# A change to a kernel

A Trainium2 kernel in raw Bass. Each change is traced through the code before it is run; then its result is given, and at the end why.

## The inputs

From the reference program:

~~~python
kernel_name = 'mk_xattn_ffn_d4_seqx_r8_194e41'
~~~

The reference program's inputs, by name, type and shape:

~~~text
x: float32 [64, 128, 128]
ctx_1024: float32 [64, 120, 128]
fside_BxSxS2_0: float32 [64, 128, 120]
mask_Bx1xSxS2_ik1: int32 [64, 1, 128, 120]
mask_BxSxS2_bk1: bool [64, 128, 120]
L0_xattn_Wq: float32 [128, 128]
L0_xattn_bq: float32 [128]
L0_xattn_Wk: float32 [128, 128]
L0_xattn_bk: float32 [128]
L0_xattn_Wv: float32 [128, 128]
L0_xattn_bv: float32 [128]
L0_xattn_Wo: float32 [128, 128]
L0_xattn_bo: float32 [128]
L0_xattn_distance_scaling: float32 []
L0_ffn_weight: float32 [128, 128]
L1_xattn_W_q: float32 [128, 128]
L1_xattn_b_q: float32 [128]
L1_xattn_W_k: float32 [128, 128]
L1_xattn_b_k: float32 [128]
L1_xattn_W_v: float32 [128, 128]
L1_xattn_b_v: float32 [128]
L1_xattn_W_o: float32 [128, 128]
L1_xattn_b_o: float32 [128]
L1_ffn_w1: float32 [512, 128]
L1_ffn_conv_w: float32 [512, 1, 3]
L1_ffn_conv_b: float32 [512]
L1_ffn_w2: float32 [128, 512]
L2_xattn_Wq: float32 [128, 128]
L2_xattn_Wk: float32 [128, 128]
L2_xattn_Wv: float32 [128, 128]
L2_xattn_Wo: float32 [128, 128]
L2_xattn_bo: float32 [128]
L2_ffn_W1: float32 [8, 128, 512]
L2_ffn_b1: float32 [8, 512]
L2_ffn_W2: float32 [8, 512, 128]
L2_ffn_b2: float32 [8, 128]
L3_xattn_Wq: float32 [128, 128]
L3_xattn_bq: float32 [128]
L3_xattn_Wk: float32 [128, 128]
L3_xattn_bk: float32 [128]
L3_xattn_Wv: float32 [128, 128]
L3_xattn_bv: float32 [128]
L3_ffn_ln1_weight: float32 [128]
L3_ffn_ln1_bias: float32 [128]
L3_ffn_ln2_weight: float32 [128]
L3_ffn_ln2_bias: float32 [128]
L3_ffn_qkv_weight: float32 [256, 128]
L3_ffn_proj_weight: float32 [128, 128]
L3_ffn_router_weight: float32 [128, 8]
L3_ffn_moe_w1: float32 [8, 128, 512]
L3_ffn_moe_w2: float32 [8, 512, 128]
~~~

## The kernel

This version passes the check below. Parts that the changes do not touch are left out, as marked.

~~~python
from contextlib import ExitStack
import numpy as np
import concourse.bass as bass
from concourse import mybir
F32 = mybir.dt.float32
BF16 = mybir.dt.bfloat16
F16 = mybir.dt.float16
I32 = mybir.dt.int32
U32 = mybir.dt.uint32
U8 = mybir.dt.uint8
ALU = mybir.AluOpType
ACT = mybir.ActivationFunctionType
AX = mybir.AxisListType
P = 128
NB = 64
NC = 120
NH = 16
DH = P // NH
HG = 4
NG = NH // HG
NE = 8
FF = 512
FC = FF // P
CAP = 2560
# ... lines 25 to 29 left out
NIN, NOUT = 4, 4
# ... lines 31 to 38 left out
def build(nc, d, out):
    with ExitStack() as ctx:
        def sb(name, shape, dt=F32):
            return ctx.enter_context(nc.sbuf_tensor(name, shape, dt))
        x = sb("x", [P, NB, P])
        h_all = sb("h_all", [P, NB, P])
        xw = sb("xw", [P, NB, ROW])
# ... lines 46 to 65 stand in the diff
        rows = sb("rows", [P, 2, P])
        stats = sb("stats", [P, NB, 6])
        rstd = sb("rstd", [P, NB])
        nmr = sb("nmr", [P, NB])
# ... lines 70 to 77 left out
        qk = sb("qk", [P, 4, FF])
        qs = qk[:, 0:2, 0:P]
        kblk = qk[:, 2:4, :]
        vpad = sb("vpad", [P, 2, HG, P])
        negmax = sb("negmax", [P, 2, NH])
        mparts = sb("mparts", [P, 2, P], BF16)
# ... lines 84 to 90 stand in the diff
        workb = ffb[:, 0, :].rearrange("p (a n) -> p a n", a=4)
        qT = ffb[:, 1, :].rearrange("p (a n) -> p a n", a=4)
        ff_flat = ffb[:, :, :].rearrange("p a n -> p (a n)")
        dist4 = ff_flat[:, 0:24 * NC].rearrange("p (b c n) -> p b c n", b=2, c=4)
# ... lines 95 to 99 left out
        nrm4, nT4, round4, scaled4 = (ex[:, k // 2, (k % 2) * 1024:(k % 2 + 1) * 1024]
# ... lines 101 to 116 left out
        zeros = xw[:, 4:8, :].rearrange("p a n -> p (a n)")[:, 0:4 * P]
# ... lines 118 to 120 left out
        hid = ex[:, :, :].rearrange("p a (c n) -> p a c n", c=FC)
        ra, rb, rc_, rd = (work[:, k, :].rearrange("p (s e) -> p s e", e=NE) for k in range(4))
        selbf = workb[:, 0, :]
        ps = ctx.enter_context(nc.psum_tensor("ps", [P, 8, 512], F32))
        a_ps = [ps[:, 0, :], ps[:, 1, :]]
# ... lines 126 to 132 stand in the diff
        b_dram = nc.dram_tensor("b_dram", [NB, P, 3 * NC], BF16, kind="Internal").ap()
        slots = nc.dram_tensor("slots", [NE * CAP, ROW], F32, kind="Internal").ap()
        z = nc.dram_tensor("z", [NZ, P], F32, kind="Internal").ap()
# ... lines 136 to 142 stand in the diff
        S = {n: ctx.enter_context(nc.semaphore(n)) for n in names}
        ATT = [0, 1, 2, 3, 4]
        USES = {n: ATT for n in names}
        USES.update({n: [0, 1, 2, 3] for n in ("xn_ready", "xbo_ready", "ctx_in0", "ctx_in1")})
        USES.update({n: [0, 1, 3] for n in ("bias_ready",)})
        USES.update({n: [1, 3] for n in ("bias_in0", "bias_in1")})
        USES.update({n: [0] for n in ("bln_ready", "biasf_ready", "bleft_ready", "bias2_ready", "bias3_ready", "b_out0", "b4_in0")})
        USES.update({n: [3] for n in ("eps_ready",)})
        USES.update({n: [4] for n in ("u_in0", "u_in1", "y_out0", "y_out1")})
        USES.update({n: [10, 11, 12, 13] for n in ("f_T", "f_xT")})
        USES.update({n: [11, 12, 13] for n in ("f_xn",)})
        USES.update({n: [10, 11] for n in ("f_mm", "f_q", "f_qT", "f_qTs", "f_out", "f_nrm", "f_o")})
        USES.update({n: [11] for n in ("f_act", "f_scale")})
        def nth(name, s, i, k=1, n=1):
            return (USES[name].index(s) * NB + i) * n + k
        def nth_dma(name, s, t):
            return 16 * (USES[name].index(s) * (NB // 2) + t + 1)
        def bc(ap, n):
            return ap.unsqueeze(1).to_broadcast([ap.shape[0], n, ap.shape[1]])
        def bl(ap, n):
            return ap.unsqueeze(2).to_broadcast([ap.shape[0], ap.shape[1], n])
        def high(ap):
            return ap.bitcast(BF16).rearrange("p (n two) -> p n two", two=2)[:, :, 1]
        def item(I, k):
            t, j = I
            return t + (j + k) // 2, (j + k) % 2
        def num(I):
            return 2 * I[0] + I[1]
        def at(tensor, i):
            if isinstance(i, int):
                return tensor[:, i, :]
            return tensor[:, bass.ds(i, 1), :].rearrange("p a n -> p (a n)")
# ... lines 175 to 194 left out
        def _(sp):
            sp.dma_start(cpack[:], d["cpack"]).then_inc(S["consts_in"], 16)
            sp.dma_start(h_all[:, 32:42, :], d["bpack"]).then_inc(S["consts_in"], 16)
            sp.dma_start(h_all[:, 42:42 + HG, :], d["selpack"]).then_inc(S["consts_in"], 16)
# ... lines 199 to 210 left out
            sp.dma_start(ex[0:3, 1, 0:FF], d["convb"].to_broadcast([3, FF])).then_inc(S["weights_in"], 16)
# ... lines 212 to 237 left out
            def attention(s):
                if s:
                    sp.wait_ge(S["stage_go"], GO[s])
                sp.dma_start(wm[:], d["wm"][s].rearrange("m p n -> p m n")).then_inc(S["stage_w_in"], 16)
                sp.dma_start(rows[:], d["rows"][s].unsqueeze(0).to_broadcast([P, 2, P])).then_inc(S["stage_w_in"], 16)
# ... lines 243 to 246 left out
                def bias_out(I):
                    t, j = I
                    sp.wait_ge(S["bias3_ready"], nth("bias3_ready", s, num(I)))
# ... lines 250 to 252 left out
                def bias_back(I, used):
                    t, j = I
                    if used:
                        sp.wait_ge(S["b_ready"], nth("b_ready", s, num(I) - 2))
# ... lines 257 to 268 left out
                def reload(I):
# ... lines 270 to 272 left out
                    if s in (1, 3):
                        sp.wait_ge(S["bias_ready"], nth("bias_ready", s, i))
# ... lines 275 to 287 left out
                def store_y(I):
                    sp.wait_ge(S["x_done"], nth("x_done", s, num(I)))
# ... lines 290 to 299 left out
            sp.dma_start(z.rearrange("(p a j) n -> p a (j n)", p=P, j=4),
                         zeros.unsqueeze(1).to_broadcast([P, NZ // P // 4, 4 * P])).then_inc(S["cleared"], 16)
# ... lines 302 to 309 left out
            sp.dma_start(rows[:], d["rows"][5].unsqueeze(0).to_broadcast([P, 2, P])).then_inc(S["stage_w_in"], 16)
# ... lines 311 to 317 left out
            sp.dma_start(rows[:], d["rows"][6].unsqueeze(0).to_broadcast([P, 2, P])).then_inc(S["stage_w_in"], 16)
# ... lines 319 to 342 left out
        def _(pe):
# ... lines 344 to 347 left out
            def attention(s):
                nk = nkeys(s)
# ... lines 350 to 355 left out
                def turn(I, first=False):
                    t, j = I
                    i = num(I)
                    if not first:
                        pe.wait_ge(S["q_ready"], nth("q_ready", s, i - 1))
                        pe.wait_ge(S["k_ready"], nth("k_ready", s, i - 1))
                    if s < 4:
                        pe.wait_ge(S["xn_ready"], nth("xn_ready", s, i))
                        pe.wait_ge(S[f"ctx_in{j}"], nth_dma("ctx_in0", s, t))
                    else:
                        pe.wait_ge(S[f"u_in{j}"], 2 * nth_dma("u_in0", s, t))
                    mm = pe.transpose(front[:, 0:P], xn[:, j, :], ident)
                    if s < 4:
                        mm = pe.transpose(front[:, P:P + NC], ctx_sb[:, j, :], ident[0:NC, 0:NC])
                    mm.then_inc(S["T_ready"], 1)
                def kv_src(j):
                    return xcT[:, j, 0:P] if s == 4 else xcT[:, j, P:P + NC]
                def project(I):
                    t, j = I
                    pe.wait_ge(S["xcT_ready"], nth("xcT_ready", s, num(I)))
                    pe.matmul(front[:, 0:P], wm[:, 0, :], xcT[:, j, 0:P], start=True, stop=True)
                    pe.matmul(front[:, P:P + nk], wm[:, 1, :], kv_src(j), start=True, stop=True
                              ).then_inc(S["proj_ready"], 1)
                def project_v(I):
                    t, j = I
                    pe.matmul(v_ps[0:nk, :], kv_src(j), wm[:, 2, :], start=True, stop=True
                              ).then_inc(S["vproj_ready"], 1)
                def scores_by_query(I, first, half):
                    t, j = I
                    i = num(I)
                    if half == 0:
                        pe.wait_ge(S["q_ready"], nth("q_ready", s, i))
                        pe.wait_ge(S["k_ready"], nth("k_ready", s, i))
                        if s in (1, 3):
                            pe.wait_ge(S["bias_ready"], nth("bias_ready", s, i))
                        if s == 0:
                            pe.wait_ge(S[f"b4_in{j}"], 4 * nth_dma("b4_in0", s, t))
                    if half or not first:
                        pe.wait_ge(S["max_ready"], nth("max_ready", s, i, 2 * half, NG))
                    pe.sem_inc(S["pe_step"], 1)
                    for m in range(4):
                        for c in range(2):
                            of = slice((2 * half + c) * 32, (2 * half + c) * 32 + 32)
                            pe.matmul(a_ps[c][32 * m:32 * m + 32, 0:HG * nk], identb[of, of], bc(bias4(j)[of, m, :], HG),
                                      start=True, stop=False, skip_group_check=True)
                    for c in range(2):
                        g = 2 * half + c
                        of = slice(g * 32, g * 32 + 32)
                        pe.matmul(a_ps[c][:, 0:HG * nk], high(qs[of, j, :]), high(kblk[of, j, 0:HG * nk]),
                                  start=False, stop=True, skip_group_check=True).then_inc(S["a_ready"], 1)
                def turn_max(I):
                    t, j = I
                    pe.wait_ge(S["mparts_ready"], nth("mparts_ready", s, num(I), 2, 2))
                    pe.transpose(mT_ps, mparts[:, j, :], identb[:]).then_inc(S["mT_out"], 1)
                def bank(g):
                    return b_ps[g // 2][0:nk, (g % 2) * 512:(g % 2) * 512 + 512]
                def scores_by_key(I, first):
                    t, j = I
                    i = num(I)
                    if not first:
                        pe.wait_ge(S["e_ready"], nth("e_ready", s, i - 1, 2, 2))
                    parts = 3 if s == 0 else 1
                    for part in range(parts):
                        for m in range(4):
                            for g in range(NG):
                                of = slice(g * 32, g * 32 + 32)
# ... lines 422 to 429 stand in the diff
                                      start=False, stop=False, skip_group_check=True)
                def less_max(I):
                    t, j = I
                    pe.wait_ge(S["mT_ready"], nth("mT_ready", s, num(I)))
                    for k in range(HG):
                        for g in range(NG):
                            of = slice(g * 32, g * 32 + 32)
# ... lines 437 to 501 stand in the diff
            def wait4(name, s, t, j, back_by=0):
                pe.wait_ge(S[name], nth(name, s, 4 * t + j - back_by))
            def hadamard_ffn():
                def four(name, I, k=3):
                    pe.wait_ge(S[name], nth(name, 10, 4 * num(I) + k))
                def turn(I, used):
                    if used:
                        four("f_xT", item(I, -1))
                    for k in range(4):
                        four("f_nrm", I, k)
                        pe.transpose(ps[:, 0, k * P:(k + 1) * P], nrm4[:, I[1], k, :], ident).then_inc(S["f_T"], 1)
# ... lines 513 to 545 left out
            def conv_ffn():
                def turn(I, used):
                    for k in range(2):
                        pair("f_xn", I, k)
                        if used and not k:
                            pair("f_xT", item(I, -1))
                        pe.transpose(ps[:, 6, k * P:(k + 1) * P], xn[:, 2 * I[1] + k, :], ident
                                     ).then_inc(S["f_T"], 1)
                def conv(I, used):
                    for k in range(2):
# ... lines 556 to 560 left out
                        for tap in range(3):
                            mm = pe.matmul(ps[:, j, :], xqT[:, j, tap:tap + P], wconv[:, tap, :],
                                           start=False, stop=tap == 2)
                        mm.then_inc(S["f_mm"], 1)
                def turn_hidden(I, used):
                    for k in range(2):
# ... lines 567 to 569 left out
                        for c in range(FC):
                            mm = pe.transpose(ps[:, 4, 256 * k + 64 * c:256 * k + 64 * c + 64].bitcast(BF16),
                                              workb[:, 2 * I[1] + k, c * P:(c + 1) * P], identb[:])
                        mm.then_inc(S["f_qT"], 1)
                def down(I, used):
                    for k in range(2):
# ... lines 576 to 578 left out
                        for c in range(FC):
                            mm = pe.matmul(ps[:, 5, k * P:(k + 1) * P], qT[:, 2 * I[1] + k, c * P:(c + 1) * P],
                                           w2q[:, c, :], start=c == 0, stop=c == FC - 1)
                        mm.then_inc(S["f_out"], 1)
# ... lines 583 to 593 left out
            def expert_ffn():
                def turn(t, bank):
                    for j in range(4):
                        wait4("f_xn", 12, t, j)
                        if bank is None:
                            wait4("f_xT", 12, t, j, 4)
                        elif not j:
                            wait4("f_xT", 12, t, 3, 4)
                        o = ps[:, j, 0:P] if bank is None else ps[:, bank, j * P:(j + 1) * P]
                        pe.transpose(o, xn[:, j, :], ident).then_inc(S["f_T"], 1)
# ... lines 604 to 622 left out
                def down(u):
# ... lines 624 to 626 left out
                    for c in range(FC):
                        pe.wait_ge(S["f_gelu"], u * FC + c + 1)
                        mm = pe.matmul(ps[:, 4 + u % 2, :], w2_sb[:, e, c, :], hid[:, u % 2, c, :],
                                       start=c == 0, stop=c == FC - 1)
                    mm.then_inc(S["f_down"], 1)
# ... lines 632 to 644 left out
            def moe():
# ... lines 646 to 651 left out
                def turn(g):
                    pe.wait_ge(S[f"slot_in{g % NIN}"], 16 * (g // NIN + 1))
                    if g >= 2:
                        pe.wait_ge(S["m_xg"], g - 1)
                    for j in range(4):
                        mm = pe.transpose(ps[:, 6 + g % 2, j * P:(j + 1) * P], slot_in[:, g % NIN, j, 0:P], ident)
                    mm.then_inc(S["m_T"], 1)
# ... lines 659 to 665 left out
                def down(g):
# ... lines 667 to 670 left out
                    for r in range(4):
                        for c in range(FC):
                            mm = pe.matmul(ps[:, 4 + g % 2, r * P:(r + 1) * P], hid[:, g % 2, c, r * P:(r + 1) * P],
                                           w2_sb[:, e, c, :], start=c == 0, stop=c == FC - 1)
                    mm.then_inc(S["f_down"], 1)
# ... lines 676 to 684 left out
            def turn_all_moe():
                for t in range(NB // 4):
                    for j in range(4):
                        wait4("f_xn", 13, t, j)
                        wait4("f_xT", 13, t, j, 4)
                        pe.transpose(ps[:, j, 0:P], at(xT_all, 4 * t + j), ident).then_inc(S["f_T"], 1)
# ... lines 691 to 704 left out
        def _(act):
# ... lines 706 to 708 left out
            def attention(s):
                nk = nkeys(s)
                def copy_turned(I):
# ... lines 712 to 714 left out
                    act.copy(xcT[:, j, 0:w], front[:, 0:w]).then_inc(S["xcT_ready"], 1)
                def scale_q(I):
                    t, j = I
                    act.wait_ge(S["proj_ready"], nth("proj_ready", s, num(I)))
                    act.activation(qs[:, j, :], front[:, 0:P], ACT.Identity, bias=qbias[:, s:s + 1],
                                   scale=QSCALE[s]).then_inc(S["q_ready"], 1)
                def copy_max(I):
# ... lines 722 to 727 stand in the diff
                    act.activation(ex[0:nk, j, c * 1024:(c + 1) * 1024], b_ps[c][0:nk, :], ACT.Exp
                                   ).then_inc(S["e_ready"], 1)
                def norm_in(I, wait=True):
# ... lines 731 to 735 left out
                    act.activation(xn[:, j, :], at(x, num(I)), ACT.Identity, bias=col(nmr, num(I)),
                                   scale=col(rstd, num(I))).then_inc(S["xn_ready"], 1)
                def body(I, has):
                    if has(1):
# ... lines 740 to 749 stand in the diff
                norm_in((0, 0), False)
                norm_in((0, 1), False)
                copy_turned((0, 0))
# ... lines 753 to 756 left out
            def turned(s, dst):
                def f(t):
                    for j in range(4):
                        act.wait_ge(S["f_T"], nth("f_T", s, 4 * t + j))
                        act.copy(dst(t, j), ps[:, j, 0:P]).then_inc(S["f_xT"], 1)
                return f
            def hadamard_ffn():
                def four(name, I, k=3):
                    act.wait_ge(S[name], nth(name, 10, 4 * num(I) + k))
                def body(I, has):
# ... lines 767 to 774 left out
                    if has(2):
                        far = item(I, 2)
# ... lines 777 to 779 left out
                        for k in range(4):
                            act.copy(nT4[:, far[1], k, :], ps[:, 0, k * P:(k + 1) * P]).then_inc(S["f_xT"], 1)
# ... lines 782 to 790 left out
            def conv_ffn():
# ... lines 792 to 800 left out
                def body(I, has):
                    if has(3):
                        norm(item(I, 3), has(1))
                    if has(1):
                        nxt = item(I, 1)
# ... lines 806 to 818 left out
                    if has(2):
                        far = item(I, 2)
# ... lines 821 to 828 left out
            def expert_ffn():
                act.wait_ge(S["stage_go"], GO[12])
                act.wait_ge(S["cleared"], 32)
                copy = turned(12, lambda t, j: at(xT_all, 4 * t + j))
                with act.Fori(0, NB // 8) as t:
                    copy(t)
                for u in range(2 * NE):
# ... lines 836 to 841 left out
                    if u < NE:
                        t = NB // 8 + u
                        act.wait_ge(S["f_T"], nth("f_T", 12, 4 * t + 3))
                        for j in range(4):
                            act.copy(at(xT_all, 4 * t + j), ps[:, 6, j * P:(j + 1) * P]).then_inc(S["f_xT"], 1)
            def hidden_in():
                def norm(dst, src, done):
                    with act.Fori(0, NB // 8) as t:
                        for j in range(8):
                            i = 8 * t + j
                            act.activation(at(dst, i), at(src, i), ACT.Identity, bias=col(nmr, i),
                                           scale=col(rstd, i)).then_inc(S[done], 1)
# ... lines 854 to 858 left out
            def moe():
                copy = turned(13, lambda t, j: work[:, j, 0:P])
# ... lines 861 to 910 left out
        def _(dve):
            chain = [0]
            def link(ins):
                chain[0] += 1
                ins.then_inc(S["dve_step"], 1)
                dve.wait_ge(S["dve_step"], chain[0])
            class Loop:
# ... lines 918 to 920 left out
                def turn(self, t):
                    self.t, self.k = t, 0
# ... lines 923 to 930 left out
            def finish_stats(n):
# ... lines 932 to 937 left out
                dve.tensor_tensor(t2[:], me, mo, ALU.add).then_inc(S["sq_in"], 1)
# ... lines 939 to 952 left out
            def all_stats(src, first, last):
                with dve.Fori(first // 8, last // 8) as t:
                    for j in range(8):
                        bn(8 * t + j, src).then_inc(S["dve_step"], 1)
                chain[0] += last - first
# ... lines 958 to 960 left out
            link(dve.tensor_copy(identb[:], cpack[:, 0:P]))
            dve.tensor_copy(causal4[:].rearrange("p a c n -> p (a c) n"), h_all[:, 32:40, :])
            dve.tensor_copy(trib[:], h_all[:, 40, :])
# ... lines 964 to 973 stand in the diff
            link(dve.scalar_tensor_tensor(dscale[:], dscale[:], -1.0, dscale[:], ALU.mult, ALU.min))
            for c in range(2):
                dve.wait_ge(S[f"x_in{c}"], 16)
# ... lines 977 to 979 left out
            dve.tensor_reduce(sm[:, 0:1], w1, AX.X, ALU.add, apply_absolute_value=True)
            dve.tensor_reduce(sm[:, 1:2], w2, AX.X, ALU.add, apply_absolute_value=True)
            link(dve.tensor_reduce(sm[:, 2:3], w0, AX.X, ALU.add, apply_absolute_value=True))
            link(dve.tensor_scalar(sm[:, 2:3], sm[:, 2:3], 1.0 / P, 1e-5, ALU.mult, ALU.max))
# ... lines 984 to 1007 left out
            def attention(s):
                nk = nkeys(s)
                def keys(I):
# ... lines 1011 to 1013 left out
                    dve.scalar_tensor_tensor(
                        kblk[:, j, 0:HG * nk].rearrange("p (a n) -> p a n", a=HG), bc(front[:, P:P + nk], HG),
                        cols[:, 2 * s + 1:2 * s + 2], bl(inmask, nk), ALU.add, ALU.mult
                    ).then_inc(S["k_ready"], 1)
# ... lines 1018 to 1028 stand in the diff
                    i = num(I)
                    for g in groups:
                        dve.wait_ge(S["a_ready"], nth("a_ready", s, i, g + 1, NG))
                        dve.tensor_reduce(negmax[:, j, HG * g:HG * g + HG],
                                          a_ps[g % 2][:, 0:HG * nk].rearrange("p (a n) -> p a n", a=HG),
                                          AX.X, ALU.max, negate=True).then_inc(S["max_ready"], 1)
                def max_parts(I):
                    t, j = I
                    i = num(I)
                    dve.wait_ge(S["max_ready"], nth("max_ready", s, i, NG, NG))
# ... lines 1039 to 1041 left out
                    if s == 3:
                        dve.tensor_scalar(hi, whole, -MASKED / 2, None, ALU.min).then_inc(S["mparts_ready"], 1)
                        dve.wait_ge(S["mparts_ready"], nth("mparts_ready", s, i, 1, 2))
                        dve.scalar_tensor_tensor(low, whole, -MASKED / 2, hi, ALU.min, ALU.subtract
                                                 ).then_inc(S["mparts_ready"], 1)
                    else:
                        dve.tensor_copy(hi, whole).then_inc(S["mparts_ready"], 1)
                        dve.wait_ge(S["mparts_ready"], nth("mparts_ready", s, i, 1, 2))
                        dve.tensor_tensor(low, whole, hi, ALU.subtract).then_inc(S["mparts_ready"], 1)
# ... lines 1051 to 1077 stand in the diff
                    i = num(I)
                    if s < 4:
                        dve.wait_ge(S["x_done"], nth("x_done", s, i))
# ... lines 1081 to 1092 stand in the diff
                        if s == 4 and has(-4):
# ... lines 1094 to 1105 stand in the diff
                if s < 4:
                    chain[0] += NB
                    dve.wait_ge(S["dve_step"], chain[0])
            def quantise(n, src, k0, hi, tmp, dst, mark, hold, out, dequant=False):
# ... lines 1110 to 1112 left out
                for j in range(n):
                    mark(dve.tensor_scalar(sc[:, k0 + j, 1:2], sc[:, k0 + j, 0:1], 1e-5, 1.0 / hi, ALU.max, ALU.mult))
# ... lines 1115 to 1166 left out
            def conv_ffn():
# ... lines 1168 to 1197 left out
                def add_out(I):
                    j = 2 * I[1]
                    for k in range(2):
# ... lines 1201 to 1203 left out
                        dve.scalar_tensor_tensor(at(x, i), ps[:, 5, k * P:(k + 1) * P], sc[:, j + k, 3:4],
                                                 at(x, i), ALU.mult, ALU.add).then_inc(S["f_o"], 1)
# ... lines 1206 to 1218 left out
            def expert_ffn():
# ... lines 1220 to 1238 left out
                for u in range(2 * NE):
# ... lines 1240 to 1243 left out
                    dve.tensor_scalar(h_all[:, half * 32:half * 32 + 32, e * 16:e * 16 + 16],
                                      ps[:, 4 + u % 2, :].rearrange("p (b n) -> p b n", n=16),
                                      b2c[:, e:e + 1], None, ALU.add).then_inc(S["f_acc"], 1)
# ... lines 1247 to 1271 left out
            def moe():
# ... lines 1273 to 1284 left out
                def body(I, has):
# ... lines 1286 to 1288 left out
                    dve.tensor_tensor(normed, normed, bc(rows[:, 0, :], 4), ALU.mult).then_inc(S["hn_scaled"], 1)
                    dve.wait_ge(S["hn_scaled"], i + 1)
                    dve.tensor_tensor(at4(xT_all, i), normed, bc(rows[:, 1, :], 4), ALU.add).then_inc(S["f_xn"], 4)
# ... lines 1292 to 1336 left out
                def turned(g):
# ... lines 1338 to 1351 left out
                    dve.tensor_tensor(less, less, first, ALU.mult).then_inc(S["m_pick"], 1)
                    dve.wait_ge(S["m_pick"], 5 * g + 4)
                    dve.tensor_tensor(part, less, c2, ALU.add).then_inc(S["m_pick"], 1)
                turned(0)
                turned(1)
                for g in range(NGR):
# ... lines 1358 to 1361 left out
                    dve.tensor_tensor(y_out[:, g % NOUT, :, :], ps[:, 4 + g % 2, :].rearrange("p (a n) -> p a n", a=4),
                                      bl(pick_c[:, g % NOUT, 1, :], P), ALU.mult).then_inc(S["m_y"], 1)
                for c in range(4):
                    dve.wait_ge(S[f"z_in{c}"], 32)
                    L = Loop(NB // 16, 1)
                    with dve.Fori(0, NB // 16) as t:
# ... lines 1368 to 1371 left out
                        dve.tensor_tensor(at4(x, i), at4(x, i), at4(xT_all, i), ALU.add).then_inc(S["x_final"], 1)
# ... lines 1373 to 1391 left out
        def _(pool):
            def settled():
                pool.sem_inc(S["pool_step"], 1)
            def attention(s):
                nk = nkeys(s)
                def bias(I, used):
# ... lines 1398 to 1401 left out
                    if s == 0:
# ... lines 1403 to 1406 left out
                        pool.tensor_tensor(biasf[:, j, :], at(logs, i), dscale[:, 0:1].to_broadcast([P, NC]), ALU.mult
                                           ).then_inc(S["biasf_ready"], 1)
                        pool.wait_ge(S["biasf_ready"], nth("biasf_ready", s, i))
                        settled()
                        pool.tensor_copy(bparts[:, j, 0, :], biasf[:, j, :]).then_inc(S["bias_ready"], 1)
                        pool.wait_ge(S["bias_ready"], nth("bias_ready", s, i))
                        pool.tensor_tensor(biasf[:, j, :], biasf[:, j, :], bparts[:, j, 0, :], ALU.subtract
                                           ).then_inc(S["bleft_ready"], 1)
                        pool.wait_ge(S["bleft_ready"], nth("bleft_ready", s, i))
                        settled()
                        pool.tensor_copy(bparts[:, j, 1, :], biasf[:, j, :]).then_inc(S["bias2_ready"], 1)
                        pool.wait_ge(S["bias2_ready"], nth("bias2_ready", s, i))
                        pool.tensor_tensor(bparts[:, j, 2, :], biasf[:, j, :], bparts[:, j, 1, :], ALU.subtract
                                           ).then_inc(S["bias3_ready"], 1)
                        return
                    if used:
                        pool.wait_ge(S["b_ready"], nth("b_ready", s, i - 2))
# ... lines 1424 to 1426 left out
                    pool.tensor_scalar(mask4[:, j, :, :].rearrange("p c n -> p (c n)"),
                                       raw[:, j, :, :].rearrange("p c n -> p (c n)"), 0.0, MASKED, ALU.is_equal, ALU.mult
                                       ).then_inc(S["bias_ready"], 1)
                def add_bo(I):
                    i = num(I)
                    if s < 3:
                        pool.wait_ge(S["xn_ready"], nth("xn_ready", s, i))
                        pool.tensor_tensor(at(x, i), at(x, i), rows[:, 1, :], ALU.add).then_inc(S["xbo_ready"], 1)
# ... lines 1435 to 1447 left out
            def expert_back():
                for half in range(2):
                    pool.wait_ge(S["f_acc"], NE * (half + 1))
                    with pool.Fori(half * NB // 8, (half + 1) * NB // 8) as t:
                        for j in range(4):
                            pool.wait_ge(S["f_back"], 4 * t + j + 1)
                            settled()
                            pool.tensor_copy(work[:, j, 0:P], at(h_all, 4 * t + j)).then_inc(S["f_cp"], 1)
            def add_hidden():
                with pool.Fori(0, NB // 4) as t:
                    pool.wait_ge(S["y_added"], t + 1)
                    for j in range(4):
                        i = 4 * t + j
                        pool.tensor_tensor(at(x, i), at(x, i), at(h_all, i), ALU.add).then_inc(S["x_added"], 1)
            def blanks():
                pool.wait_ge(S["stage_go"], GO[10])
                pool.memset(zeros, 0.0).then_inc(S["blank_ready"], 1)
# ... lines 1465 to 1497 left out
def kernel(**inputs):
# ... lines 1499 to 1502 left out
    eye = np.eye(P, dtype=f)
    had = np.array([[1.0]])
    while had.shape[0] < P:
        had = np.block([[had, had], [had, -had]])
    had = (had / np.sqrt(P)).astype(f)
    p = np.arange(P)
    groupmask = (p[:, None] // (HG * DH) == np.arange(NG)[None]).astype(f)
    inmask = (p[:, None] // DH % HG == np.arange(HG)[None]).astype(f)
    descend = np.broadcast_to(np.arange(NE, 0, -1, dtype=f), (P, NE))
# ... lines 1512 to 1519 stand in the diff
    turned = [np.tile(m.reshape(4, 32, P).transpose(1, 0, 2), (4, 1, 1)) for m in (causal2, causal4)]
    bpack = np.concatenate(turned + [tri[:, None, :], np.ones((P, 1, P), f)], axis=1)
    sel = ((p[:, None] % 32 < 2 * HG) & (p[:, None] % HG == np.arange(HG)[None])).astype(f)
    selpack = np.ascontiguousarray(np.broadcast_to(sel[:, :, None], (P, HG, P)))
    h = np.arange(P) // DH
    r = (h // 2) * 4 * DH
    e = np.arange(P) % DH
    qkv = a["L3_ffn_qkv_weight"]
    moe_q, moe_k, moe_v = qkv[r + (h % 2) * DH + e], qkv[r + 2 * DH + e], qkv[r + 3 * DH + e]
    z = np.zeros((P, P), f)
    wm = np.stack([np.stack([w.T for w in ws]) for ws in (
        [a["L0_xattn_W" + c] for c in "qkvo"],
        [a["L1_xattn_W_" + c] for c in "qkvo"],
        [a["L2_xattn_W" + c] for c in "qkvo"],
# ... lines 1534 to 1545 stand in the diff
        "cpack": cpack, "bpack": bpack, "selpack": selpack, "wm": wm, "cols": cols, "rows": rows,
        "dscale": a["L0_xattn_distance_scaling"].reshape(1, 1), "router": a["L3_ffn_router_weight"],
        "L0_w": a["L0_ffn_weight"], "w1T": a["L1_ffn_w1"].T,
        "w2T": a["L1_ffn_w2"].T.reshape(FC, P, P).transpose(1, 0, 2),
# ... lines 1550 to 1562 left out
~~~

## The check

Each version is built for the chip and then run in the instruction-level simulator with its race detector on. The run must end, and the outputs must be finite and agree with the reference within bounds. A version can fail by a data race, a semaphore race, a deadlock, NaN or inf, wrong values, a read of memory that it has not written, or a refusal by the build. The simulator fills memory that was never written with NaN and refuses most reads of bytes that still belong to an earlier tile.

## Change 1, to the kernel above

~~~diff
--- before.py
+++ after.py
@@ -46,20 +46,20 @@
         xT_all = xw[:, :, 0:P]
         w1_sb = sb("w1_sb", [P, NE, FF])
         w2_sb = sb("w2_sb", [P, NE, FC, P])
-        cpack = sb("cpack", [P, 3 * P + NG + HG + 3 * NE + 2 + NB])
+        cpack = sb("cpack", [P, 3 * P + NG + HG + 3 * NE + 2 + NB + NH // 2 * (DH + 1)])
         ident, hada, onesf = cpack[:, 0:P], cpack[:, P:2 * P], cpack[:, 2 * P:3 * P]
         groupmask, inmask = cpack[:, 3 * P:3 * P + NG], cpack[:, 3 * P + NG:3 * P + NG + HG]
         descend = cpack[:, 3 * P + NG + HG:3 * P + NG + HG + NE]
         behind = cpack[:, 3 * P + NG + HG + NE:3 * P + NG + HG + NE + 2]
         first_slot = cpack[:, 3 * P + NG + HG + NE + 2:3 * P + NG + HG + 2 * NE + 2]
         expert_no = cpack[:, 3 * P + NG + HG + 2 * NE + 2:3 * P + NG + HG + 3 * NE + 2]
-        token_row = cpack[:, 3 * P + NG + HG + 3 * NE + 2:]
+        token_row = cpack[:, 3 * P + NG + HG + 3 * NE + 2:3 * P + NG + HG + 3 * NE + 2 + NB]
+        pick9 = cpack[:, 3 * P + NG + HG + 3 * NE + 2 + NB:]
         identb = sb("identb", [P, P], BF16)
         causal4 = sb("causal4", [P, 2, 4, P], BF16)
         trib = sb("trib", [P, P], BF16)
         onesb = sb("onesb", [P, P], BF16)
         selb = sb("selb", [P, HG, P], BF16)
-        onesp = sb("onesp", [P, HG, HG * DH])
         wm = sb("wm", [P, 4, P])
         cols = sb("cols", [P, 10])
         qbias = sb("qbias", [P, 5])
@@ -84,7 +84,9 @@
         mT = sb("mT", [P, 2, P], BF16)
         ex = sb("ex", [P, 2, NH * P])
         ffb = sb("ffb", [P, 2, NH * P], BF16)
-        rec = sb("rec", [P, 2, P])
+        rec = sb("rec", [P, 2, NH])
+        pv_sb = qk[:, 0:2, P:3 * P]
+        o_sb = qk[:, 0:2, 3 * P:4 * P]
         oT = sb("oT", [P, 2, P])
         y_sb = sb("y_sb", [P, 2, P])
         work = qk[:, :, :]
@@ -126,7 +128,8 @@
         b_ps = [ps[:, 2:4, :].rearrange("p a n -> p (a n)"), ps[:, 4:6, :].rearrange("p a n -> p (a n)")]
         front, back = ps[:, 6, :], ps[:, 7, :]
         mT_ps = ps[:, 0, 0:64].bitcast(BF16)
-        num_ps, den_ps, v_ps = (back[:, k * P:(k + 1) * P] for k in range(3))
+        v_ps = front[:, 2 * P:3 * P]
+        pv_ps, oT_ps, tr_ps = back[:, 0:2 * P], back[:, 0:P], back[:, 2 * P:2 * P + NH * (DH + 1)]
         o_ps = front[:, 3 * P:4 * P]
         u_dram = nc.dram_tensor("u_dram", [NB, P, P], F32, kind="Internal").ap()
         y_dram = nc.dram_tensor("y_dram", [NB, P, P], F32, kind="Internal").ap()
@@ -136,7 +139,7 @@
         names = """consts_in weights_in stage_w_in u_out ctx_in0 ctx_in1 bias_in0 bias_in1 pe_step b_out0 b_out1 b4_in0 b4_in1 u_in0 u_in1
             y_out0 y_out1 y_in0 y_in1 y_in2 y_in3 moe_w_in out_done stage_go sq_in sq_out dve_step setup_dve setup_pe
             xn_ready T_ready xcT_ready proj_ready vproj_ready vpad_ready q_ready k_ready bln_ready
-            biasf_ready bias_ready bleft_ready bias2_ready bias3_ready a_ready max_ready mparts_ready mT_out mT_ready b_ready e_ready pv_ready rec_ready eps_ready
+            biasf_ready bias_ready bleft_ready bias2_ready bias3_ready a_ready max_ready mparts_ready mT_out mT_ready b_ready e_ready pv_ready pvs_ready tr_ready oT_out oT_ready rec_ready eps_ready
             o_ready wo_ready xbo_ready x_done
             f_nrm f_o f_scale q0_step scaled qx_step qh_step f_xn f_T f_xT f_mm f_q f_qT f_qTs f_out f_act f_up f_gelu f_down f_acc f_cp f_back f_backT
             f_lg f_copied h_ready un_ready hn_ready hn_scaled u_made y_added x_added x_in0 x_in1 dist_in0 dist_in1 dist_in2 dist_in3 blank_ready cleared dealt slot_in0 slot_in1 slot_in2 slot_in3 z_out0 z_out1 z_out2 z_out3 z_in0 z_in1 z_in2 z_in3 m_T m_xg m_pick m_y routed x_final tiny_ready pool_step route_dve route_pe route_act ffn2_done sp_step""".split()
@@ -422,8 +425,9 @@
                                 mine = bank(g).rearrange("p (a n) -> p a n", a=HG)[:, :, 32 * m:32 * m + 32]
                                 pe.matmul(mine, bias4(j, part)[of, m, :], bc(identb[of, of], HG),
                                           start=part == 0 and m == 0, stop=False, skip_group_check=True)
-                    turn_max(I)
                     for k in range(HG):
+                        if k == 2:
+                            turn_max(I)
                         for g in range(NG):
                             of = slice(g * 32, g * 32 + 32)
                             pe.matmul(bank(g)[:, k * P:(k + 1) * P], kblk[of, j, k * nk:(k + 1) * nk], qs[of, j, :],
@@ -437,65 +441,76 @@
                             mm = pe.matmul(bank(g)[:, k * P:(k + 1) * P], selb[of, k, 0:nk], mT[of, j, :],
                                            start=False, stop=True, skip_group_check=True)
                     mm.then_inc(S["b_ready"], 1)
-                def numerators(I):
+                def values(I):
                     t, j = I
                     pe.wait_ge(S["vpad_ready"], nth("vpad_ready", s, num(I)))
                     pe.wait_ge(S["e_ready"], nth("e_ready", s, num(I), 2, 2))
-                    for k in range(HG):
-                        for g in range(NG):
-                            of = slice(g * 32, g * 32 + 32)
-                            h = g * HG + k
-                            pe.matmul(num_ps[of, :], vpad[0:nk, j, k, of], ex[0:nk, j, h * P:(h + 1) * P],
-                                      start=k == 0, stop=k == HG - 1, skip_group_check=True)
-                def denominators(I):
-                    t, j = I
-                    for k in range(HG):
-                        for g in range(NG):
-                            of = slice(g * 32, g * 32 + 32)
-                            h = g * HG + k
-                            mm = pe.matmul(den_ps[of, :], onesp[0:nk, k, :], ex[0:nk, j, h * P:(h + 1) * P],
-                                           start=False, stop=k == HG - 1, skip_group_check=True)
+                    for b in range(2):
+                        for k in range(2):
+                            for g in range(NG):
+                                of = slice(g * 32, g * 32 + 32)
+                                h = g * HG + 2 * b + k
+                                mm = pe.matmul(pv_ps[of, b * P:(b + 1) * P], vpad[0:nk, j, 2 * k + b, of],
+                                               ex[0:nk, j, h * P:(h + 1) * P], start=b == 0 and k == 0, stop=k == 1,
+                                               skip_group_check=True)
                     mm.then_inc(S["pv_ready"], 1)
+                def by_row(I):
+                    t, j = I
+                    pe.wait_ge(S["pvs_ready"], nth("pvs_ready", s, num(I)))
+                    for b in range(2):
+                        mm = pe.matmul(tr_ps[:, b * 72:b * 72 + 72], pv_sb[:, j, b * P:(b + 1) * P], pick9,
+                                       start=True, stop=True)
+                    mm.then_inc(S["tr_ready"], 1)
+                def turn_out(I):
+                    t, j = I
+                    pe.wait_ge(S["o_ready"], nth("o_ready", s, num(I)))
+                    pe.transpose(oT_ps, o_sb[:, j, :], ident).then_inc(S["oT_out"], 1)
                 def project_out(I):
                     t, j = I
-                    pe.wait_ge(S["o_ready"], nth("o_ready", s, num(I)))
-                    if s == 3:
-                        mm = pe.transpose(o_ps, oT[:, j, :], ident)
-                    else:
-                        mm = pe.matmul(o_ps, oT[:, j, :], wm[:, 3, :], start=True, stop=True)
-                    mm.then_inc(S["wo_ready"], 1)
+                    pe.wait_ge(S["oT_ready"], nth("oT_ready", s, num(I)))
+                    pe.matmul(o_ps, oT[:, j, :], wm[:, 3, :], start=True, stop=True).then_inc(S["wo_ready"], 1)
                 def body(I, has):
                     now, done, last, nxt, far = I, item(I, -2), item(I, -1), item(I, 1), item(I, 2)
                     if has(0):
                         scores_by_key(now, not has(-1))
+                    if has(-2) and s != 3:
+                        turn_out(done)
+                    if has(0):
                         less_max(now)
                     if has(1):
                         scores_by_query(nxt, False, 0)
-                    if has(-2):
+                    if has(-2) and s != 3:
                         project_out(done)
-                    if has(2):
-                        turn(far)
                     if has(0):
                         pe.wait_ge(S["vpad_ready"], nth("vpad_ready", s, num(now)))
                     if has(1):
                         project_v(nxt)
+                    if has(2):
+                        turn(far)
                     if has(-1):
-                        numerators(last)
+                        if has(-2):
+                            pe.wait_ge(S["o_ready"], nth("o_ready", s, num(done)))
+                            if s != 3:
+                                pe.wait_ge(S["oT_ready"], nth("oT_ready", s, num(done)))
+                        values(last)
                     if has(1):
                         scores_by_query(nxt, False, 1)
+                    if has(2):
+                        if has(-2) and s != 3:
+                            pe.wait_ge(S["x_done"], nth("x_done", s, num(done)))
+                        pe.wait_ge(S["vpad_ready"], nth("vpad_ready", s, num(nxt)))
+                        project(far)
                     if has(-1):
-                        denominators(last)
-                    if has(2):
-                        if has(-2):
-                            pe.wait_ge(S["x_done"], nth("x_done", s, num(done)))
-                        project(far)
+                        by_row(last)
                 pe.wait_ge(S["stage_go"], GO[s])
                 pe.wait_ge(S["stage_w_in"], W_IN[s])
                 turn((0, 0), True)
+                pe.wait_ge(S["xcT_ready"], nth("xcT_ready", s, 0))
+                project_v((0, 0))
                 project((0, 0))
-                project_v((0, 0))
                 scores_by_query((0, 0), True, 0)
                 scores_by_query((0, 0), True, 1)
+                pe.wait_ge(S["vpad_ready"], nth("vpad_ready", s, 0))
                 turn((0, 1))
                 project((0, 1))
                 steps(pe, body)
@@ -722,6 +737,14 @@
                     t, j = I
                     act.wait_ge(S["mT_out"], nth("mT_out", s, num(I)))
                     act.copy(mT[:, j, :], mT_ps).then_inc(S["mT_ready"], 1)
+                def copy_out(I):
+                    t, j = I
+                    act.wait_ge(S["oT_out"], nth("oT_out", s, num(I)))
+                    act.copy(oT[:, j, :], oT_ps).then_inc(S["oT_ready"], 1)
+                def copy_values(I):
+                    t, j = I
+                    act.wait_ge(S["pv_ready"], nth("pv_ready", s, num(I)))
+                    act.copy(pv_sb[:, j, :], pv_ps).then_inc(S["pvs_ready"], 1)
                 def exps(I, c):
                     t, j = I
                     act.wait_ge(S["b_ready"], nth("b_ready", s, num(I)))
@@ -740,10 +763,15 @@
                         scale_q(item(I, 1))
                     if has(0):
                         copy_max(I)
+                    if has(-2) and s != 3:
+                        copy_out(item(I, -2))
+                    if has(0):
                         exps(I, 0)
                         exps(I, 1)
                     if has(2):
                         copy_turned(item(I, 2))
+                    if has(-1):
+                        copy_values(item(I, -1))
                     if has(3):
                         norm_in(item(I, 3))
                 act.wait_ge(S["stage_go"], GO[s])
@@ -964,10 +992,10 @@
             dve.tensor_copy(onesb[:], h_all[:, 41, :])
             dve.tensor_copy(selb[:], h_all[:, 42:42 + HG, :])
             dve.memset(mparts[:], 0.0)
-            link(dve.memset(onesp[:], 0.0))
-            for k in range(HG):
-                dve.memset(onesp[:, k, k * DH:(k + 1) * DH], 1.0)
-            dve.memset(vpad[:], 0.0)
+            link(dve.memset(vpad[:], 0.0))
+            for k in range(2):
+                dve.memset(vpad[:, :, 2 * k:2 * k + 2, :].rearrange("p j b (c n) -> p j (b c) n", n=HG * DH)
+                           [:, :, :, 16 * k + DH:16 * k + DH + 1], 1.0)
             dve.memset(xqT[:], 0.0)
             for s in range(5):
                 dve.tensor_scalar(qbias[:, s:s + 1], cols[:, 2 * s:2 * s + 1], QSCALE[s], None, ALU.mult)
@@ -1018,11 +1046,10 @@
                 def values_in(I):
                     t, j = I
                     dve.wait_ge(S["vproj_ready"], nth("vproj_ready", s, num(I)))
-                    by_head = "p (c k e) -> p k c e", {"c": NG, "k": HG}
                     own = vpad[0:nk, j, :, :].rearrange("p k n -> p (k n)")
-                    own = bass.AP(own.tensor, own.offset, [own.ap[0], [P + DH, HG], [HG * DH, NG], [1, DH]])
-                    dve.tensor_tensor(own, v_ps[0:nk, :].rearrange(by_head[0], **by_head[1]),
-                                      rows[0:nk, 0, :].rearrange(by_head[0], **by_head[1]), ALU.add
+                    own = bass.AP(own.tensor, own.offset, [own.ap[0], [2 * P + 2 * DH, 2], [HG * DH, 2 * NG], [1, DH]])
+                    dve.tensor_tensor(own, v_ps[0:nk, :].rearrange("p (k m e) -> p k m e", k=2, e=DH),
+                                      rows[0:nk, 0, :].rearrange("p (k m e) -> p k m e", k=2, e=DH), ALU.add
                                       ).then_inc(S["vpad_ready"], 1)
                 def maxima(I, groups):
                     t, j = I
@@ -1051,27 +1078,33 @@
                 def divide(I):
                     t, j = I
                     i = num(I)
-                    dve.wait_ge(S["pv_ready"], nth("pv_ready", s, i))
-                    den = den_ps
+                    dve.wait_ge(S["tr_ready"], nth("tr_ready", s, i))
+                    by_head = tr_ps.rearrange("p (h e) -> p h e", e=DH + 1)
+                    den = by_head[:, :, DH]
                     if s == 3:
-                        dve.tensor_scalar(rec[:, j, :], den_ps, 1e-6, None, ALU.add).then_inc(S["eps_ready"], 1)
+                        dve.tensor_scalar(rec[:, j, :], den, 1e-6, None, ALU.add).then_inc(S["eps_ready"], 1)
                         dve.wait_ge(S["eps_ready"], nth("eps_ready", s, i))
                         den = rec[:, j, :]
                     dve.reciprocal(rec[:, j, :], den).then_inc(S["rec_ready"], 1)
                     dve.wait_ge(S["rec_ready"], nth("rec_ready", s, i))
-                    dve.tensor_tensor(oT[:, j, :], num_ps, rec[:, j, :], ALU.mult).then_inc(S["o_ready"], 1)
+                    dve.tensor_tensor(o_sb[:, j, :].rearrange("p (h e) -> p h e", e=DH), by_head[:, :, 0:DH],
+                                      bl(rec[:, j, :], DH), ALU.mult).then_inc(S["o_ready"], 1)
                 def add_out(I, has):
                     t, j = I
                     i = num(I)
+                    if s == 3:
+                        dve.wait_ge(S["o_ready"], nth("o_ready", s, i))
+                        dve.tensor_tensor(at(x, i), o_sb[:, j, :], at(x, i), ALU.add).then_inc(S["x_done"], 1)
+                        return
                     if has(2):
                         dve.wait_ge(S["xcT_ready"], nth("xcT_ready", s, i + 4))
-                    if s < 4:
-                        dve.wait_ge(S["wo_ready"], nth("wo_ready", s, i))
-                        if s < 3:
-                            dve.wait_ge(S["xbo_ready"], nth("xbo_ready", s, i))
+                    elif has(1):
+                        dve.wait_ge(S["vproj_ready"], nth("vproj_ready", s, i + 3))
+                    dve.wait_ge(S["wo_ready"], nth("wo_ready", s, i))
+                    if s < 3:
+                        dve.wait_ge(S["xbo_ready"], nth("xbo_ready", s, i))
                         ins = dve.tensor_tensor(at(x, i), o_ps, at(x, i), ALU.add)
                     else:
-                        dve.wait_ge(S["wo_ready"], nth("wo_ready", s, i))
                         ins = dve.tensor_copy(y_sb[:, j, :], o_ps)
                     ins.then_inc(S["x_done"], 1)
                 def new_stats(I):
@@ -1081,12 +1114,10 @@
                         bn(i).then_inc(S["dve_step"], 1)
                 def body(I, has):
                     done, nxt = item(I, -2), item(I, 1)
+                    if has(-2):
+                        divide(done)
                     if has(1):
                         keys(nxt)
-                    if has(-2):
-                        divide(done)
-                    if has(0):
-                        values_in(I)
                     if has(1):
                         maxima(nxt, (0, 1))
                     if has(-2):
@@ -1094,12 +1125,19 @@
                             dve.wait_ge(S[f"y_out{done[1]}"], 2 * nth_dma("y_out0", 4, done[0] - 1))
                         add_out(done, has)
                     if has(1):
+                        if has(2):
+                            dve.wait_ge(S["xcT_ready"], nth("xcT_ready", s, num(I) + 2))
+                        if has(-1):
+                            dve.wait_ge(S["pv_ready"], nth("pv_ready", s, num(I) - 1))
+                        values_in(nxt)
+                    if has(-2):
+                        new_stats(done)
+                    if has(1):
                         maxima(nxt, (2, 3))
                         max_parts(nxt)
-                    if has(-2):
-                        new_stats(done)
                 dve.wait_ge(S["stage_w_in"], W_IN[s])
                 keys((0, 0))
+                values_in((0, 0))
                 maxima((0, 0), range(NG))
                 max_parts((0, 0))
                 steps(dve, body)
@@ -1512,8 +1550,12 @@
     behind = -(p[:, None] > np.arange(2)[None]).astype(f)
     expert_no = np.broadcast_to(np.arange(NE, dtype=f), (P, NE))
     token_row = (p[:, None] * NB + np.arange(NB)[None] + NZ // 2).astype(f)
+    pick9 = np.zeros((P, NH // 2 * (DH + 1)), f)
+    for m in range(NH // 2):
+        for e in range(DH + 1):
+            pick9[16 * m + e, (DH + 1) * m + e] = 1.0
     cpack = np.concatenate([eye, had, np.ones((P, P), f), groupmask, inmask, descend, behind,
-                            expert_no * CAP, expert_no, token_row], axis=1)
+                            expert_no * CAP, expert_no, token_row, pick9], axis=1)
     causal2 = np.where(p[None] <= p[:, None], 0.0, MASKED).astype(f)
     causal4 = np.where((p[None] // NB == p[:, None] // NB) & (p[None] <= p[:, None]), 0.0, MASKED).astype(f)
     tri = (p[:, None] < p[None]).astype(f)
@@ -1534,12 +1576,19 @@
         [a["L3_xattn_W" + c] for c in "qkv"] + [z],
         [moe_q, moe_k, moe_v, a["L3_ffn_proj_weight"]])])
     zr = np.zeros(P, f)
+    pos = np.arange(P)
+    slot, lane = pos // DH, pos % DH
+    by_slot = (slot % HG // 2 * 8 + slot // HG * 2 + slot % 2) * DH + lane
+    by_value = (slot // NG % 2 * 8 + slot % NG * 2 + slot // 8) * DH + lane
+    wm[:, 0:2] = wm[:, 0:2][:, :, :, by_slot]
+    wm[:, 2] = wm[:, 2][:, :, by_value]
     cols = np.stack([a["L0_xattn_bq"], a["L0_xattn_bk"], a["L1_xattn_b_q"], a["L1_xattn_b_k"], zr, zr,
-                     a["L3_xattn_bq"], a["L3_xattn_bk"], zr, zr], axis=1)
+                     a["L3_xattn_bq"], a["L3_xattn_bk"], zr, zr], axis=1)[by_slot]
     rows = np.stack([np.stack(v) for v in (
         [a["L0_xattn_bv"], a["L0_xattn_bo"]], [a["L1_xattn_b_v"], a["L1_xattn_b_o"]],
         [zr, a["L2_xattn_bo"]], [a["L3_xattn_bv"], zr], [zr, zr],
         [a["L3_ffn_ln1_weight"], a["L3_ffn_ln1_bias"]], [a["L3_ffn_ln2_weight"], a["L3_ffn_ln2_bias"]])])
+    rows[0:5, 0] = rows[0:5, 0][:, by_value]
     arrays = {
         "x": a["x"], "ctx": a["ctx_1024"], "dist": a["fside_BxSxS2_0"],
         "mask1": a["mask_Bx1xSxS2_ik1"].reshape(NB, P, NC), "mask3": a["mask_BxSxS2_bk1"],
~~~

### Trace

1. The diff in order.
- cpack grows by 72 columns (pick9); onesp goes.
- rec shrinks to [P,2,16]. pv_sb and o_sb become parts of qk.
- v_ps moves to bank 6 columns 256:384. pv_ps (0:256), oT_ps (0:128) and tr_ps (256:400) share bank 7.
- Semaphores pvs_ready, tr_ready, oT_out and oT_ready are new.
- PE: turn_max moves; values, by_row and turn_out replace numerators and denominators; project_out uses oT_ready; body and prologue are reordered.
- ACT: copy_out and copy_values are new.
- DVE: setup of vpad, values_in, divide, add_out and body order.
- Host: pick9 and permutations of wm, cols and rows.

2. SBUF columns. `qs = qk[:, 0:2, 0:P]` holds 0:128, pv_sb 128:384 and o_sb 384:512 of slots 0 and 1; kblk holds slots 2 and 3. They are disjoint. cpack, with pick9, is loaded by the existing DMA; host and device both add 8*9 = 72 columns. onesp (512 floats) and the smaller rec free more than cpack adds.

3. vpad layout. Setup memsets vpad under `link`, then writes 1.0 at column 16k+8 of each 32-column block. values_in steps [2*128+16, 2], [32, 8], [1, 8]: slot 2k+b, block c, lanes 16k..16k+7. Column 16k+8 is never overwritten. by_value orders columns as k*64 + b*32 + c*8 + lane, and the read "(k m e)" has m = 4b+c, so they agree. values() uses slot `2 * k + b` and head g*HG+2b+k. The output row 32g+16k+e in block b is picked by pick9 row 16m+e with m = 2g+k, which lands at head index 8b+m. by_value sends value position b*64+m*8 to original head slot 4*m+2b-type entries; by_slot is the inverse arrangement for q and k, where slot 4g+2b+k takes head 8b+2g+k. Consistent.

4. Could bank 7 accumulation break? Per quadrant, the start matmul is b=0, k=0. It clears that quadrant's bits in the whole bank, so b=1, k=0 overwrites and k=1 adds, as the Trainium skill's page on PSUM describes. by_row starts only after pvs_ready, when the pv group is finished. Clearing bits does not clear data. Closed.

5. Could two engines meet in bank 7? At step i: turn_out(i-2) waits o_ready(i-2), so the DVE read of tr_ps is over, and the ACT read of pv_ps for i-2 was covered by pvs_ready in by_row at step i-1. values(i-1) waits o_ready(i-2) and oT_ready(i-2). by_row(i-1) waits pvs_ready(i-1). For s == 3 the oT parts are skipped on all engines. Closed.

6. Bank 6. project_out(i-2) follows q_ready and k_ready of i+1. project_v(i+1) and turn(i+2) come before add_out reads o_ps, since `nth("xcT_ready", s, i + 4)` is block i+2's copy. values_in(i+1) waits the same xcT. project(i+2) waits x_done(i-2) and vpad_ready(i+1). At step 62 has(2) is false, and `nth("vproj_ready", s, i + 3)` waits project_v(63) instead. At step 63 project_out(61) is behind DVE's divide(61), which is later in DVE's order than values_in(63). Closed.

7. vpad reuse: values_in(i+1) writes slot (i-1)%2 and waits pv_ready(i-1). At step 0 has(-1) is false, so slot 1 has no earlier reader in the stage. Closed.

8. Cycle within one stage at middle step i? PE turn_out(i-2) needs divide(i-2), which needs tr_ready(i-2) from step i-1, whose pvs_ready comes from ACT body i-1. ACT copy_max precedes copy_out, matching PE's turn_max before turn_out. DVE's values_in needs pv_ready(i-1), which PE issues before half 1 of the scores; half 1 needs only maxima (0,1). No cycle inside stages 0, 1 and 2.

9. Counts across stages. `USES = {n: ATT for n in names}` with `ATT = [0, 1, 2, 3, 4]` gives oT_out, oT_ready and wo_ready all five stages; none of the printed USES.update lines names them, and the diff adds none. nth is index(s)*64 + i + 1. Which stages increment them? PE: `if has(-2) and s != 3: turn_out(done)` and `if has(-2) and s != 3: project_out(done)`; ACT: `if has(-2) and s != 3: copy_out(...)`. So stage 3 adds 0 to each. Before the change stage 3 did increment wo_ready, by `mm = pe.transpose(o_ps, oT[:, j, :], ident)`; that branch is removed.

10. Values. Stages 0, 1 and 2 wait 1..64, 65..128 and 129..192, and all are met. Stage 3 runs without them: x_done, o_ready, pvs_ready, tr_ready and eps_ready still count 64 each. At stage 4 oT_out stands at 192. In body step 2, PE runs turn_out(0): `nth("o_ready", 4, 0)` = 257 is met, since o_ready counted in stage 3, and oT_out becomes 193. ACT's copy_out(0) waits `nth("oT_out", 4, 0)` = 4*64+0+1 = 257. Only 193 has arrived, and further turn_out calls come in later PE steps.

11. Can PE go on and fill the count? PE's next waits in step 2 are project_out(0): `nth("oT_ready", 4, 0)` = 257, while oT_ready is 192 and only ACT's blocked copy_out raises it. ACT stands before exps(2), PE stands at project_out(0) at latest, and DVE waits wo_ready 257 or a score PE has not issued. All three are stuck. oT_out and oT_ready are new names, so every increment is in the diff; no unseen line supplies the missing 64. Stage 4 is real: `else 2 * nth_dma("u_in0", s, t)` and the five-entry wm stack serve it.

12. Weighing. The bank 6 and 7 sharing, the new slots and the permutations close by printed waits. The 64 missing counts of oT_out and oT_ready at stage 4 arise on every schedule, and stages 0 to 3 show nothing earlier. The forecast is that stage 4 stops in its third step with ACT waiting for 257 against 193, so the run does not end.

Verdict before the run: it deadlocks (chance of passing: 4 in 100).

### Result

The version deadlocked.

~~~text
DeadlockException: Deadlock detected!
simulate(): machine quiescent with 16 timeline(s) still parked — deadlock:
  Core 0: PE waits for ACT, ACT waits for PE.
  The program has branches, so an instruction said to be still to come may never run.
  Core 0: PE is stuck at I-9442 (Matmult, kernel.py:471): oT_ready (Sem154) is 192 and must be >= 257. ACT I-15257 (TensorCopy, kernel.py:743) would add 1, but ACT is stuck at it; 11 more instructions would add to it.
  Core 0: ACT is stuck at I-15257 (TensorCopy, kernel.py:743): oT_out (Sem153) is 193 and must be >= 257. PE I-9403 (Matmult, kernel.py:467) adds 1 on each pass of its loop, and PE is stuck in that loop at I-9442; 11 more instructions would add to it.
  Core 0: DVE is stuck at I-20990 (EventSemaphore, just before kernel.py:1108): xcT_ready (Sem131) is 260 and must be >= 261. ACT I-15269 (TensorCopy, kernel.py:730) would add 1, but comes 4 instructions after I-15257, where ACT is stuck; 7 more in
~~~

## Trying a fix

Steps 9 to 11 found it: oT_out 193 and oT_ready 192 face 257, and DVE's xcT_ready 260 of 261 waits behind ACT. A repair must count only stages 0, 1, 2 and 4, for wo_ready too; the USES table mends every wait at once.

~~~diff
--- before.py
+++ after.py
@@ -152,4 +152,5 @@
         USES.update({n: [0] for n in ("bln_ready", "biasf_ready", "bleft_ready", "bias2_ready", "bias3_ready", "b_out0", "b4_in0")})
         USES.update({n: [3] for n in ("eps_ready",)})
+        USES.update({n: [0, 1, 2, 4] for n in ("oT_out", "oT_ready", "wo_ready")})
         USES.update({n: [4] for n in ("u_in0", "u_in1", "y_out0", "y_out1")})
         USES.update({n: [10, 11, 12, 13] for n in ("f_T", "f_xT")})
~~~

With four entries, the waits of stage 4 begin at 3 * 64 + 1 = 193, which is what its first turn_out, copy_out and project_out supply; stages 0 to 2 keep their values. A left-out wait on wo_ready for stage 3 would now fail the build, though none is printed. Stage 4 and the later stages have not yet run to the end with the new layout, so a hidden second fault is possible, but the printed waits and permutations hold. Chance of passing: 86 in 100.

The patched version passed the check.

The patched version passes, so every wait of stage 4 is met in the simulator; it was not run on a chip. The added line cures the fault and adds no order. It gives up nothing of the change. The text before the patch says a repair "must count only stages 0, 1, 2 and 4"; that is false, since stage 3 could also add the missing counts by itself. No run tested the wo_ready entry alone.

## Why change 1 failed

The rule comes from the code: `nth` multiplies a stage's place in `USES` by NB, so for each stage that waits, the stages listed before it must be exactly those that have already incremented the semaphore. Before the change stage 3 raised wo_ready by `mm = pe.transpose(o_ps, oT[:, j, :], ident)`, so the default list held. The Trainium skill's page on debugging hangs lists unsatisfiable semaphore waits as a cause, so a chip would hang too (not run).

The trace in hindsight. The verdict was right, by the right cause. Steps 9 and 10 decided it.

Step 2 is false in "onesp (512 floats)"; [P, HG, HG\*DH] is 4\*32 = 128 floats per partition, 512 bytes. With rec shrinking by 224 floats and cpack growing by 72, space still falls by 280 floats.

Step 3 is false in "value position b\*64+m\*8 to original head slot 4\*m+2b-type entries": position k\*64+m\*8, with m = 4b+c, takes head 8b+2c+k. Nor is by_slot the inverse of by_value: it takes slot 4g+2b+k to head 8b+2g+k, as the step itself goes on to say. Its conclusion stands.

Step 11 is false in "DVE waits wo_ready 257 or a score PE has not issued": DVE waits for xcT_ready in `add_out`, ahead of its wo_ready wait. It is also false in "PE's next waits in step 2 are project_out(0)": after turn_out, PE first passes the waits of `less_max(now)` and `scores_by_query(nxt, False, 0)`. They were met, and PE did stop at project_out(0).

The patched version's pass bears out the bank sharing and the permutations in the simulator only.

To carry over. When a change makes one stage skip the increments of a semaphore whose targets come from a per-stage table, recount the targets of every later stage that waits on it, and do so for every semaphore the skipped calls raised, old or new.
